# A change to a kernel

A Trainium2 kernel in raw Bass. Each change is traced through the code before it is run; then its result is given, and at the end why.

## The inputs

The reference program's inputs, by name, type and shape:

~~~text
x: float32 [16, 256, 256]
ctx_768: float32 [16, 77, 192]
mask_BxS2_bk0: bool [16, 77]
mask_BxS_bf1: bool [16, 256]
mask_BxS2_bf1: bool [16, 77]
L0_attn_W: float32 [256, 256]
L0_xattn_W_q: float32 [256, 512]
L0_xattn_W_k: float32 [192, 512]
L0_xattn_W_v: float32 [192, 512]
L0_xattn_W_o: float32 [512, 256]
L0_xattn_b_o: float32 [256]
L0_ffn_router_w: float32 [256, 8]
L0_ffn_router_b: float32 [8]
L0_ffn_W1: float32 [8, 256, 1024]
L0_ffn_b1: float32 [8, 1024]
L0_ffn_W2: float32 [8, 1024, 256]
L0_ffn_b2: float32 [8, 256]
L1_attn_ln1_g: float32 [256]
L1_attn_ln1_b: float32 [256]
L1_attn_ln2_g: float32 [256]
L1_attn_ln2_b: float32 [256]
L1_attn_time_mix_k: float32 [256]
L1_attn_time_mix_v: float32 [256]
L1_attn_time_mix_r: float32 [256]
L1_attn_time_decay: float32 [256]
L1_attn_time_first: float32 [256]
L1_attn_Wk: float32 [256, 256]
L1_attn_Wv: float32 [256, 256]
L1_attn_Wr: float32 [256, 256]
L1_attn_Wo: float32 [256, 256]
L1_attn_cmix_k: float32 [256]
L1_attn_cmix_r: float32 [256]
L1_attn_Wck: float32 [1024, 256]
L1_attn_Wcv: float32 [256, 1024]
L1_attn_Wcr: float32 [256, 256]
L1_xattn_Wq: float32 [256, 128]
L1_xattn_Wk: float32 [192, 128]
L1_xattn_Wv: float32 [192, 256]
L1_xattn_W_film_in: float32 [256, 512]
L1_xattn_b_film_in: float32 [512]
L1_xattn_W_film_out: float32 [256, 512]
L1_xattn_b_film_out: float32 [512]
L1_xattn_g_norm_in: float32 [256]
L1_xattn_b_norm_in: float32 [256]
L1_xattn_g_norm_out: float32 [256]
L1_xattn_b_norm_out: float32 [256]
L1_xattn_g_ffn: float32 [256]
L1_xattn_b_ffn: float32 [256]
L1_xattn_W1: float32 [256, 1024]
L1_xattn_b1: float32 [1024]
L1_xattn_W2: float32 [1024, 256]
L1_xattn_b2: float32 [256]
L1_xattn_log_dt: float32 [256]
L1_xattn_A_re: float32 [256, 64]
L1_xattn_A_im: float32 [256, 64]
L1_xattn_C_re: float32 [256, 64]
L1_xattn_C_im: float32 [256, 64]
L1_xattn_D_skip: float32 [256]
L1_xattn_mod_gate: float32 []
L1_ffn_weights: float32 [256, 256]
L1_ffn_scale: float32 [256]
L1_ffn_bias: float32 [256]
~~~

## The kernel

This version passes the check below. Parts that the changes do not touch are left out, as marked.

~~~python
from contextlib import ExitStack
import numpy as np
import concourse.bass as bass
from concourse import mybir
F32 = mybir.dt.float32
I32 = mybir.dt.int32
U32 = mybir.dt.uint32
U8 = mybir.dt.uint8
ALU = mybir.AluOpType
ACT = mybir.ActivationFunctionType
AX = mybir.AxisListType
P = 128
B, S, D = 16, 256, 256
KD = D // P
NT = B * S // P
# ... lines 16 to 22 left out
    engine.sem_inc(s["settled"], 1)
# ... lines 24 to 30 left out
def semaphores(nc, ctx, prefix, names):
    return groups(nc, ctx, (prefix, names))[0]
# ... lines 33 to 51 left out
        last = nc.vector.bn_stats(st[:, t, :], x)
# ... lines 53 to 56 left out
        last = nc.vector.bn_aggr(mv[:, t, :], st[:, t, :])
# ... lines 58 to 66 left out
def past(engine, sem, i):
    if i >= 0:
        engine.wait_ge(sem, i + 1)
def attention_and_router(nc, args, X, k, hot, xs_dram, chunks, cxT, cxU, sent, scattered):
    WINDOW, KEYS = 64, 192
    J, C, H, DH, E = 77, 192, 8, 64, 8
# ... lines 73 to 75 left out
    with ExitStack() as ctx:
        def sb(name, shape, dt=F32):
            return ctx.enter_context(nc.sbuf_tensor("A_" + name, shape, dt))
        def ps(name, shape):
            return ctx.enter_context(nc.psum_tensor("A_" + name, shape, F32))
# ... lines 81 to 84 left out
        rw, rb, number = sb("rw", [P, KD, E]), sb("rb", [P, E]), sb("number", [P, E])
# ... lines 86 to 119 left out
        def x_of(i):
            return X[:, 2 * i:2 * i + 2, :]
# ... lines 122 to 157 left out
        def _(pool):
# ... lines 159 to 173 left out
            def rstd(s, mv, var, out, i):
                pool.wait_ge(s["aggr"], i + 1)
                nc.gpsimd.tensor_scalar(var[:], mv[:, :, 1], EPS, None, ALU.add).then_inc(s["var"], 1)
                pool.wait_ge(s["var"], i + 1)
                nc.gpsimd.tensor_tensor(out[:], var[:], k["minus_half"][:], ALU.pow).then_inc(s["rstd"], 1)
# ... lines 179 to 212 left out
        def _(dve):
            ve = nc.vector
            def stats(s, st, mv, x, i):
                for t in range(2):
                    last = ve.bn_stats(st[:, t, :], x[:, t, :])
                last.then_inc(s["stats"], 1)
                dve.wait_ge(s["stats"], i + 1)
                for t in range(2):
                    last = ve.bn_aggr(mv[:, t, :], st[:, t, :])
                last.then_inc(s["aggr"], 1)
            def apply(s, mv, rs, x, h, i):
                dve.wait_ge(s["rstd"], i + 1)
                for t in range(2):
                    last = ve.tensor_scalar(h[:, t, :], x[:, t, :], mv[:, t, 0:1], rs[:, t:t + 1],
                                            ALU.subtract, ALU.mult)
                last.then_inc(s["h"], 1)
# ... lines 229 to 391 left out
        def _(act):
# ... lines 393 to 400 left out
            def queries(i, half):
                act.wait_ge(b[("q01", "q23")[half]], i + 1)
                ac.activation(qTB[:, 2 * half:2 * half + 2, :], p_qa[:, half, :].rearrange("p (m q) -> p m q", m=2),
                              ACT.Copy, scale=float(DH) ** -0.5).then_inc(b[("qT01", "qT23")[half]], 1)
            def queries_A(i):
                act.wait_ge(a["qp"], i + 1)
                ac.activation(qTA[:], p_qo[:], ACT.Copy).then_inc(a["qT"], 1)
# ... lines 408 to 416 left out
            def values(i):
                act.wait_ge(b["v"], i // 2 + 1)
                for parity, bank in ((0, p_out[0:J, :]), (1, p_turn[0:J].rearrange("p a b -> p (a b)"))):
                    ac.activation(v[:, parity, :], bank, ACT.Copy).then_inc(b["vcopy"], 1)
            def turned_probs_A(i):
                act.wait_ge(a["prTp"], i + 1)
                ac.activation(prTA[:], p_A[:], ACT.Copy).then_inc(a["prT"], 1)
# ... lines 424 to 441 left out
            def turned_probs_B(i, t):
                act.wait_ge(b[f"T{t}"], i + 1)
                src = p_qa if t == 0 else p_s
                ac.activation(prTB[:, :, t, :], src[0:J].rearrange("j a (c q) -> j (a c) q", q=P),
                              ACT.Copy).then_inc(b[f"prT{t}"], 1)
# ... lines 447 to 456 left out
            ac.activation(cxe[:, :, 1, :], cx[:, :, P:C], ACT.Copy).then_inc(ld["cxe"], 1)
# ... lines 458 to 492 left out
        def _(pe):
            te = nc.tensor
# ... lines 495 to 547 left out
            def scores_A(i):
                pe.wait_ge(a["qT"], i + 1)
# ... lines 550 to 589 left out
            def attend_A(i):
                pe.wait_ge(a["prT"], i + 1)
                pe.wait_ge(a["qT"], i + 1)
# ... lines 593 to 649 left out
            for n in range(B + 4):
# ... lines 651 to 656 left out
                if n == 3:
                    pe.wait_ge(ld["rw"], 32)
# ... lines 659 to 699 left out
def place_rows(nc, args, hot, place, owner, source, W2, loaded, sent, E, BLOCKS):
    with ExitStack() as ctx:
        def sb(name, shape, dt=F32):
            return ctx.enter_context(nc.sbuf_tensor("R_" + name, shape, dt))
        tot, row = sb("tot", [P, E]), sb("row", [P, NT, E])
# ... lines 705 to 709 left out
        c = semaphores(nc, ctx, "Rc", "number counts step place owner")
# ... lines 711 to 755 left out
def expert_blocks(nc, args, k, owner, source, xs_dram, ys_dram, W2, loaded, scattered, E, F, BLOCKS, X, y, ahead, lw, folded_film,
# ... lines 757 to 759 left out
    with ExitStack() as ctx:
        def sb(name, shape, dt=F32):
            return ctx.enter_context(nc.sbuf_tensor("F_" + name, shape, dt))
        def ps(name, shape):
            return ctx.enter_context(nc.psum_tensor("F_" + name, shape, F32))
        xs, b1, b2 = sb("xs", [P, XB, D]), sb("b1", [P, 2, FB]), sb("b2", [P, 2, D])
        st, mv = sb("st", [P, 6]), sb("mv", [P, 2])
        var, rstd = sb("var", [P, 1]), sb("rstd", [P, 1])
# ... lines 768 to 777 left out
        gate = sb("gate", [P, 1])
# ... lines 779 to 790 left out
        row = spare[0:1, 3840:4864]
# ... lines 792 to 810 left out
        def _(sp):
# ... lines 812 to 847 left out
            def store_film():
                sp.wait_ge(c["row"], 1)
                sp.dma_start(folded_row, row).then_inc(c["out"], 16)
                sp.wait_ge(c["fold"], 1)
                sp.dma_start(folded_film, Wvf).then_inc(c["out"], 16)
            def turn_kernel():
# ... lines 854 to 861 left out
                sp.dma_start(KT, kdram.rearrange("(k p) d -> p k d", p=P)).then_inc(c["again"], 16)
# ... lines 863 to 909 left out
        def _(pool):
            for i in range(BLOCKS):
# ... lines 912 to 914 left out
                nc.gpsimd.tensor_tensor(rstd[:], var[:], k["minus_half"][:, 0:1], ALU.pow).then_inc(s["rstd"], 1)
        @block.vector
        def _(dve):
            ve = nc.vector
            def stats(i):
                dve.wait_ge(dma[f"xs{i % XB}"], 16 * (i // XB + 1))
                ve.bn_stats(st[:], xs[:, i % XB, :]).then_inc(s["stats"], 1)
                dve.wait_ge(s["stats"], i + 1)
                ve.bn_aggr(mv[:], st[:]).then_inc(s["aggr"], 1)
            def normalise(i):
                dve.wait_ge(s["rstd"], i + 1)
# ... lines 926 to 950 left out
            def fold_row():
# ... lines 952 to 958 left out
                ve.tensor_tensor(row[:, 0:D], row[:, 0:D], g_in[0:1, :], ALU.mult).then_inc(c["row"], 1)
# ... lines 960 to 1045 left out
            def add_skip():
                dve.wait_ge(c["again"], 16)
# ... lines 1048 to 1106 left out
        def _(act):
# ... lines 1108 to 1127 left out
            def keep_film(kb):
                act.wait_ge(c["vf"], kb + 1)
                nc.scalar.activation(Wvf[:, kb, :].rearrange("p (a f) -> p a f", a=2), p_k2, ACT.Copy,
                                     scale=gate[:, 0:1]).then_inc(c["copied"], 1)
# ... lines 1132 to 1154 left out
                    last = nc.tensor.transpose(p_hT[:, kb * P:(kb + 1) * P], h[:, kb * P:(kb + 1) * P], k["ident"][:])
# ... lines 1156 to 1225 left out
def latest(engine, *users):
    for sem, i in users:
        if 0 <= i < B:
            engine.wait_ge(sem, i + 1)
            return
def mixing_and_state_space(nc, args, k, place, ys_dram, cxT, cxU, out, ahead, lw, folded_film, folded_row, spectrum_in):
    J, C, H, DH, DM = 77, 192, 4, 32, 4 * D
# ... lines 1233 to 1238 stand in the diff
    ROWS = ("L1_xattn_g_norm_out", "L1_xattn_b_norm_out", "L1_xattn_b2", "L1_ffn_bias")
    with ExitStack() as ctx:
        def sb(name, shape, dt=F32):
            return ctx.enter_context(nc.sbuf_tensor("E_" + name, shape, dt))
        def ps(name, shape):
            return ctx.enter_context(nc.psum_tensor("E_" + name, shape, F32))
        w = {"sign": sb("sign", [P, KD, D]), "scale": sb("scale", [P, D]), "Wvf": sb("Wvf", [P, 2, 4 * D]),
             "VW": sb("VW", [J + 1, 4 * D])}
        fourier = {"fwd": sb("fwd", [P, 2 * P]), "spec": sb("spec", [P, 4, D])}
        inv, Wq, Wk = sb("inv", [P, 2, P]), sb("Wq", [P, KD, P]), sb("Wk", [P, 2, P])
# ... lines 1249 to 1254 stand in the diff
        rowb = {n: sb(n, [P, D]) for n in ROWS}
        col = {n: ahead[n] for n in COLUMNS}
# ... lines 1257 to 1259 left out
        X = sb("X", [P, 2 * RING, D])
# ... lines 1261 to 1267 left out
        L1, L2, LE, L3, L4, L6 = (norm(n) for n in ("1", "2", "E", "3", "4", "6"))
        v2D, rsD, v2E, rsE = (sb(n, [P, 2]) for n in ("v2D", "rs2D", "v2E", "rs2E"))
        hD, n1D, x1 = sb("hD", [P, 2, 2, D]), sb("n1D", [P, 2, D]), sb("x1", [P, 2, D])
        mix, mixB = sb("mix", [P, 3, KD, S]), sb("mixB", [P, 2, 3, KD, S])
        cmix, cmixB = sb("cmix", [P, 2, KD, S]), sb("cmixB", [P, 2, 2, KD, S])
        diff, ex4 = sb("diff", [P, KD, S]), sb("ex4", [P, 4, KD, S])
        val, gate = sb("val", [P, KD, S]), sb("gate_", [P, KD, S])
# ... lines 1275 to 1283 left out
        am, amT = sb("am", [P, 2, J]), sb("amT", [J + 1, S])
        fo, tB = sb("fo", [P, 2, D]), sb("tB", [P, 4, D])
        tA, tC, tD = sb("tA", [P, 4, D]), u[:], x1[:]
        n3, xb = sb("n3", [P, 2, D]), sb("xb", [P, 2, D])
        ob = tB[:, 0:2]
        p_T, p_Y = ps("pT", [P, 2, 256]), ps("pY", [P, 2, 256])
        p_K, p_U, p_S = ps("pK", [P, 4, 256]), ps("pU", [P, 4, 256]), ps("pS", [P, 2, 512])
        row = {n: rowb[n][:].unsqueeze(1).to_broadcast([P, 2, D]) for n in ROWS}
        d = semaphores(nc, ctx, "D", "init cols ag1 rs1 rsD h n1 T1 mA mB mix kp vp rp diff val gate r4 r123 ppn ex "
                       "num den inv rw state op x1 ag2 rs2 n2 xx1")
# ... lines 1294 to 1300 stand in the diff
        block = ctx.enter_context(nc.Block())
# ... lines 1302 to 1307 stand in the diff
            return p_U[:].rearrange("p q d -> p (q d)").rearrange("p (a f) -> p a f", a=2) if b % 2 else p_S[:]
        @block.sync
        def _(sp):
# ... lines 1311 to 1334 left out
            def load_context(j):
                if j >= 2:
                    sp.wait_ge(e["fp1"], j - 1)
                sp.dma_start(VW[j % 2][0:J, :], vw_dram[j % 2, J * (j // 2):J * (j // 2) + J]).then_inc(cw[f"vw{j % 2}"], 16)
# ... lines 1339 to 1344 left out
            load_context(0)
            load_context(1)
# ... lines 1347 to 1358 stand in the diff
            steps = 0
            def chained(instruction):
                nonlocal steps
                steps += 1
                instruction.then_inc(step["pool"], 1)
# ... lines 1364 to 1370 stand in the diff
                        out=X[:, n % (2 * RING), :], out_offset=None, in_=ys_dram,
                        in_offset=bass.IndirectOffsetOnAxis(ap=place[:, n:n + 1].bitcast(U32), axis=0)
                    ).then_inc(fet[f"x{t % RING}"], 16)
            def rstd(aggr, L, sem, i, users):
                pool.wait_ge(aggr, i + 1)
                for user in users:
                    past(pool, user, i - 1)
                chained(g.tensor_scalar(L["var"][:], L["mv"][:, :, 1], EPS, None, ALU.add))
                chained(g.tensor_scalar(L["nm"][:], L["mv"][:, :, 0], -1.0, None, ALU.mult))
                settled()
                chained(g.tensor_tensor(L["rs"][:], L["var"][:], k["minus_half"][:], ALU.pow))
                settled()
                g.tensor_tensor(L["nmr"][:], L["nm"][:], L["rs"][:], ALU.mult).then_inc(sem, 1)
# ... lines 1384 to 1400 left out
            def state(t):
# ... lines 1402 to 1411 left out
                g.tensor_tensor(aa[:], aa[:], ex4[:, 3], ALU.add).then_inc(d["state"], 1)
            def add_norm_bias(i):
                pool.wait_ge(e["h"], i + 1)
                pool.wait_ge(e["agE"], i + 1)
                g.tensor_tensor(x_of(i), x_of(i), row["L1_xattn_b_norm_out"], ALU.add).then_inc(f["Xb"], 1)
            def add_b2(i):
                pool.wait_ge(e["xt"], i + 1)
                past(pool, f["x"], i - 1)
                g.tensor_tensor(xb[:], fo[:], row["L1_xattn_b2"], ALU.add).then_inc(e["xb"], 1)
            def add_x1(t):
                pool.wait_ge(d["x1"], t + 1)
                pool.wait_ge(d["h"], t + 1)
                g.tensor_tensor(x_of(t), x_of(t), x1[:], ALU.add).then_inc(d["xx1"], 1)
# ... lines 1425 to 1430 stand in the diff
            g.memset(pp[:], -1e38).then_inc(d["init"], 1)
# ... lines 1432 to 1436 left out
            g.memset(amT[64:J + 1, :], 1.0).then_inc(d["init"], 1)
# ... lines 1438 to 1442 left out
                pool.wait_ge(d["init"], 7 + hd)
# ... lines 1444 to 1470 stand in the diff
        def _(dve):
            v = nc.vector
            steps = 0
            def chained(instruction):
                nonlocal steps
                steps += 1
                instruction.then_inc(step["dve"], 1)
            def settled():
                dve.wait_ge(step["dve"], steps)
            def stats(L, x, sem):
                for a in range(2):
                    last = v.bn_stats(L["st"][:, a, :], x[:, a, :])
                chained(last)
                settled()
                for a in range(2):
                    last = v.bn_aggr(L["mv"][:, a, :], L["st"][:, a, :])
                last.then_inc(sem, 1)
# ... lines 1488 to 1507 left out
            def stats_1(t):
                dve.wait_ge(fet[f"x{t % RING}"], 32 * (t // RING + 1))
                past(dve, d["rsD"], t - 1)
                stats(L1, x_of(t), d["ag1"])
            def add_mix(t):
                dve.wait_ge(d["mA"], t + 1)
                past(dve, d["mB"], t - 1)
                v.tensor_tensor(mix[:], mix[:], mixB[:, (t + 1) % 2], ALU.add).then_inc(d["mix"], 1)
            def difference(t):
# ... lines 1517 to 1519 left out
                v.tensor_tensor(diff[:], pp[:], p_K[:, 0:2], ALU.subtract).then_inc(d["diff"], 1)
            def new_maximum(t):
                dve.wait_ge(d["r4"], t + 1)
                dve.wait_ge(d["diff"], t + 1)
                v.tensor_tensor(pp[:], p_K[:, 0:2], ex4[:, 3], ALU.add).then_inc(d["ppn"], 1)
            def numerator(t):
# ... lines 1526 to 1529 left out
                v.tensor_tensor(num[:], ex4[:, 0], aa[:], ALU.mult).then_inc(d["num"], 1)
# ... lines 1531 to 1534 left out
            def denominator(t):
                settled()
                v.tensor_tensor(ex4[:, 0], ex4[:, 0], ex4[:, 1], ALU.add).then_inc(d["den"], 1)
            def invert(t):
                dve.wait_ge(d["den"], t + 1)
                v.reciprocal(ex4[:, 0], ex4[:, 0]).then_inc(d["inv"], 1)
            def gated(t):
# ... lines 1542 to 1544 left out
                dve.wait_ge(d["gate"], t + 1)
                v.scalar_tensor_tensor(out=num[:], in0=gate[:], scalar=1.0, in1=num[:], op0=ALU.add,
                                       op1=ALU.mult).then_inc(d["rw"], 1)
            def residual(t):
# ... lines 1549 to 1551 left out
                v.scalar_tensor_tensor(out=x1[:], in0=p_Y[:], scalar=0.5, in1=hD[:, t % 2], op0=ALU.mult,
                                       op1=ALU.add).then_inc(d["x1"], 1)
                dve.wait_ge(d["x1"], t + 1)
# ... lines 1555 to 1571 left out
            def keys(j):
                past(dve, e["sc"], j - 1)
                chained(v.tensor_scalar(vbias[:], vmask[:, j, :], 1.0, 1e30, ALU.subtract, ALU.mult))
                dve.wait_ge(e["qT"], j + 1)
# ... lines 1576 to 1616 left out
            def film(j, t):
# ... lines 1618 to 1620 left out
                chained(v.tensor_tensor(u[:, t, :], u[:, t, :], p_S[:, 0, 0:D], ALU.mult))
                settled()
                v.tensor_tensor(u[:, t, :], u[:, t, :], p_S[:, 0, D:2 * D], ALU.add).then_inc(e["u"], 1)
                dve.wait_ge(e[f"fo{t}"], j + 1)
                v.tensor_tensor(hE[:, j % 2, t, :], hE[:, j % 2, t, :], p_S[:, 1, D:2 * D], ALU.add).then_inc(e["hs"], 1)
            def spectrum(i):
# ... lines 1627 to 1633 stand in the diff
                    v.tensor_tensor(dst, p_U[:], fourier["spec"][:, part:part + 1, :].to_broadcast([P, 4, D]), ALU.mult)
                for part, dst in ((2, tC), (3, tD)):
# ... lines 1636 to 1638 left out
                if i >= LAST:
                    dve.wait_ge(e["tAB"], i + 1)
                    chained(v.tensor_tensor(tB[:, 2:4], tB[:, 2:4], tD, ALU.add))
                    chained(v.tensor_tensor(tA[:, 2:4], tA[:, 2:4], tC, ALU.add))
                    settled()
# ... lines 1644 to 1654 left out
            def add_network(p):
                dve.wait_ge(e["ffp"], 2 * p + 2)
                dve.wait_ge(e["xb"], p + 1)
                v.tensor_tensor(xb[:], p_Y[:], xb[:], ALU.add).then_inc(f["xf"], 1)
                dve.wait_ge(f["xf"], p + 1)
                stats(L4, xb, f["ag4"])
            def norm_out(p):
                dve.wait_ge(f["rs4"], p + 1)
                dve.wait_ge(f["Xb"], p + 1)
                gO = rowb["L1_xattn_g_norm_out"]
                for a in range(2):
                    chained(v.scalar_tensor_tensor(out=xb[:, a, :], in0=xb[:, a, :], scalar=L4["mv"][:, a, 0:1], in1=gO[:],
                                                   op0=ALU.subtract, op1=ALU.mult))
                for a in range(2):
                    dve.wait_ge(step["dve"], steps - 1 + a)
# ... lines 1670 to 1677 stand in the diff
                    dve.wait_ge(f["out"], 16 * p)
                v.tensor_tensor(ob, p_U[:, 2:4], row["L1_ffn_bias"], ALU.add).then_inc(f["z"], 1)
            def bounded(p):
                dve.wait_ge(f["z"], p + 1)
                chained(v.tensor_scalar(ob, ob, 100.0, -100.0, ALU.min, ALU.max))
                settled()
                v.tensor_tensor(ob, ob, x_of(p), ALU.add).then_inc(f["ob"], 1)
            def sign_and_scale():
                sign = w["sign"][:]
# ... lines 1687 to 1691 left out
                v.tensor_tensor(sign, sign, w["scale"][:].unsqueeze(1).to_broadcast([P, KD, D]),
                                ALU.mult).then_inc(f["sign"], 1)
# ... lines 1694 to 1699 left out
            for n in range(B + 4):
                t, c, j, i, p = n, n - 1, n - 2, n - 3, n - 4
                if n == 1:
                    dve.wait_ge(d["init"], 10)
# ... lines 1704 to 1717 stand in the diff
                    scores(j)
                if 0 <= c < B:
# ... lines 1720 to 1734 stand in the diff
                    gated(t)
                if 0 <= c < B:
# ... lines 1737 to 1744 left out
                    average(j)
                if t + 2 < B:
# ... lines 1747 to 1754 stand in the diff
                    keys(c)
        @block.scalar
        def _(act):
            a_ = nc.scalar
            steps = 0
            def chained(instruction):
                nonlocal steps
                steps += 1
                instruction.then_inc(step["act"], 1)
            def settled():
                act.wait_ge(step["act"], steps)
            def apply(L, x, y, sem):
                for a in range(2):
                    last = a_.activation(y[:, a, :], x[:, a, :], ACT.Identity, bias=L["nmr"][:, a:a + 1],
                                         scale=L["rs"][:, a:a + 1])
                last.then_inc(sem, 1)
            def again(h, y, r, sem):
# ... lines 1772 to 1802 left out
            def values(t):
# ... lines 1804 to 1806 left out
                a_.activation(val[:], p_K[:, 2:4], ACT.Copy).then_inc(d["val"], 1)
            def gates(t):
                act.wait_ge(d["rp"], t + 1)
                a_.activation(gate[:], p_Y[:], ACT.Tanh, scale=0.5).then_inc(d["gate"], 1)
# ... lines 1811 to 1823 left out
            def exps_D(t):
# ... lines 1825 to 1827 left out
                a_.activation(ex4[:], ex4[:], ACT.Exp, scale=-1.0).then_inc(d["ex"], 1)
# ... lines 1829 to 1832 left out
            def gate_channel(t):
                act.wait_ge(z["rr"], t + 1)
                past(act, z["x"], t - 1)
                a_.activation(gate2[:], p_Y[:], ACT.Tanh, scale=0.5).then_inc(z["gate2"], 1)
# ... lines 1837 to 1840 left out
            def square(t, half):
# ... lines 1842 to 1844 left out
                a_.activation(part, part, ACT.Square).then_inc(z[f"kk{half}"], 1)
# ... lines 1846 to 1855 left out
            def turned(sem, to, i):
                act.wait_ge(sem, i + 1)
                a_.activation(xT[:], p_T[:], ACT.Copy).then_inc(to, 1)
            def queries(j):
                act.wait_ge(e["qk"], j + 1)
                past(act, e["kTz"], j - 1)
                a_.activation(qkT[:], p_T[:].rearrange("p a q -> p (a q)")[:, 0:S + J], ACT.Copy).then_inc(e["qT"], 1)
# ... lines 1863 to 1869 left out
            def keep_context(*batches):
                for b in batches:
# ... lines 1872 to 1875 left out
                    a_.activation(held[0:count, b % 2, :].rearrange("j (a f) -> j a f", a=2), context_bank(b)[0:count],
                                  ACT.Copy).then_inc(e["vc"], 1)
            def average(j):
# ... lines 1879 to 1881 left out
                a_.activation(amT[0:J, :], p_T[0:J, 0, :], ACT.Copy).then_inc(e["amT"], 1)
            def film(j, t):
                past(act, e["xb"], j - 1)
                act.wait_ge(e[f"fp{t}"], j + 1)
                a_.activation(fo[:, t, :], p_S[:, 1, 0:D], ACT.Copy).then_inc(e[f"fo{t}"], 1)
# ... lines 1887 to 1895 left out
            def gelu(i, half):
                for bank in range(2):
                    act.wait_ge(e[f"gp{half}{bank}"], i + 1)
                    for q in (2 * bank, 2 * bank + 1):
                        fb = 4 * half + q
                        last = a_.activation(hid[:, fb, :], p_U[:, q, :], ACT.Gelu, bias=b1[:, fb:fb + 1])
                    last.then_inc(e[f"g{half}{bank}"], 1)
            def h_6(p):
                act.wait_ge(f["rs6"], p + 1)
# ... lines 1905 to 1910 stand in the diff
            n_1(0)
            act.wait_ge(d["cols"], 2)
# ... lines 1913 to 1916 left out
            for n in range(B + 4):
# ... lines 1918 to 1924 left out
                    gates(t)
                    falls(t)
# ... lines 1927 to 1938 stand in the diff
                if t + 1 < B:
# ... lines 1940 to 1956 left out
                if 0 <= i < B:
                    turned_3(i)
# ... lines 1959 to 1967 stand in the diff
                    average(j)
                if t < B:
# ... lines 1970 to 1985 left out
        def _(pe):
            te = nc.tensor
            def turn(x):
                for a in range(2):
                    for kb in range(KD):
                        last = te.transpose(p_T[:, kb, a * P:(a + 1) * P], x[:, a, kb * P:(kb + 1) * P], k["ident"][:])
                return last
            def rows_times(x, W, to):
                for a in range(2):
                    for kb in range(KD):
                        last = te.matmul(to[:, a, :], x[:, kb, a * P:(a + 1) * P], W[:, kb, :],
                                         start=kb == 0, stop=kb == KD - 1)
# ... lines 1998 to 2004 stand in the diff
                    for kb in range(KD):
                        last = te.matmul(to[:, o, :], Wkvr[:, m, kb, o * P:(o + 1) * P], mix[:, m, kb, :],
                                         start=kb == 0, stop=kb == KD - 1)
                return last
            def keys_D(n, t):
                pe.wait_ge(d["mix"], t + 1)
                latest(pe, (z["rl10"], n - 2), (d["ppn"], n - 1))
                mixed(0, p_K[:, 0:2]).then_inc(d["kp"], 1)
            def values_D(n, t):
                latest(pe, (z["rl11"], n - 2), (d["val"], n - 1))
                mixed(1, p_K[:, 2:4]).then_inc(d["vp"], 1)
# ... lines 2016 to 2018 left out
            def out_product(n, t):
                pe.wait_ge(d["rw"], t + 1)
                latest(pe, (z["g2"], n - 1), (d["gate"], n))
                rows_times(num, Wo, p_Y).then_inc(d["op"], 1)
# ... lines 2023 to 2026 left out
            def receptance(n, c):
                pe.wait_ge(z["cmix"], c + 1)
                latest(pe, (d["gate"], n), (f["xf"], n - 4), (d["x1"], n - 1))
                rows_times(cmix[:, 1], Wcr, p_Y).then_inc(z["rr"], 1)
            def channel(n, c, half):
                for bank in range(2):
                    if half:
                        pe.wait_ge(z[f"rl0{bank}"], c + 1)
# ... lines 2035 to 2041 left out
                    last.then_inc(z[f"kkp{half}{bank}"], 1)
# ... lines 2043 to 2056 left out
            def queries_keys(j):
# ... lines 2058 to 2062 left out
                te.matmul(p_T[:, 1, 0:J], Wk[rows, 1, :], cxU[rows, j % 2, j // 2, :], start=False, stop=True).then_inc(e["qk"], 1)
            def scores(j):
                pe.wait_ge(e["qT"], j + 1)
# ... lines 2066 to 2092 left out
            def film(j, t):
                if t == 0:
                    pe.wait_ge(e["amT"], j + 1)
# ... lines 2096 to 2110 left out
            def inverse(n, i):
                pe.wait_ge(e["Y"], 2 * i + 2)
                latest(pe, (z["gate2"], n - 1), (d["gate"], n), (f["xf"], n - 4))
                for a in range(2):
                    for part in range(2):
                        last = te.matmul(p_Y[:, a, :], inv[:, part, :], tA[:, 2 * a + part, :],
                                         start=part == 0, stop=part == 1)
# ... lines 2118 to 2124 stand in the diff
                    pe.wait_ge(e["n3T"], i + 1)
                    pe.wait_ge(e["tAB"], i + 1)
# ... lines 2127 to 2133 stand in the diff
                        for kb in range(KD):
                            last = te.matmul(p_U[:, q, :], W1[:, kb, fb * P:(fb + 1) * P], xT[:, kb, :],
                                             start=kb == 0, stop=kb == KD - 1)
                    last.then_inc(e[f"gp{half}{bank}"], 1)
            def network(n, i, a, first, end):
                if a == 0:
                    latest(pe, (d["x1"], n), (z["g2"], n - 1), (e["Yr"], n - 3))
                for fb in range(first, end):
                    if a == 0 and fb % 2 == 0:
                        pe.wait_ge(e[f"g{fb // 4}{fb // 2 % 2}"], i + 1)
                    last = te.matmul(p_Y[:, a, :], hid[:, fb, a * P:(a + 1) * P], W2[:, fb, :],
# ... lines 2145 to 2147 left out
            def turn_6(n, p):
                pe.wait_ge(f["h6"], p + 1)
                latest(pe, (z["cB"], n - 1), (e["qT"], n - 2), (e["amT"], n - 3), (e["n3T"], n - 4))
                turn(n3).then_inc(f["T6"], 1)
            def project(n, p):
# ... lines 2153 to 2158 stand in the diff
            pe.wait_ge(lw["kvr"], 48)
            for n in range(B + 4):
# ... lines 2161 to 2164 left out
                if n == 4:
                    pe.wait_ge(f["sign"], 1)
# ... lines 2167 to 2175 left out
                    receptance_D(n, t)
                if n == 0:
# ... lines 2178 to 2195 stand in the diff
                if n == 1:
                    context(8)
# ... lines 2198 to 2209 left out
                    out_product(n, t)
                if n == 0:
# ... lines 2212 to 2225 stand in the diff
                    film(j, 0)
# ... lines 2227 to 2230 left out
def build(nc, args, out):
    E, F = 8, 1024
    BLOCKS = (B * S + E * (P - 1)) // P
    FB = F // P
    with ExitStack() as ctx:
        def sb(name, shape, dt=F32):
            return ctx.enter_context(nc.sbuf_tensor(name, shape, dt))
        k = {"ident": sb("ident", [P, P]), "zero": sb("zero", [P, P]), "minus_half": sb("minus_half", [P, 2])}
# ... lines 2239 to 2244 left out
        lw = semaphores(nc, ctx, "Lw", "kvr columns masks rows first second third")
# ... lines 2246 to 2250 left out
        with ExitStack() as early:
# ... lines 2252 to 2255 left out
            sent = {"ones": early.enter_context(nc.sbuf_tensor("C_ones", [P, P], F32)),
                    "seen": seen,
                    "rank": early.enter_context(nc.sbuf_tensor("C_rank", [P, NT], F32))}
            loaded = list(semaphores(nc, early, "C", " ".join(f"w{e}" for e in range(E))).values())
            scattered = semaphores(nc, early, "Cx", "scattered")["scattered"]
# ... lines 2261 to 2298 left out
~~~

## The check

Each version is built for the chip and then run in the instruction-level simulator with its race detector on. The run must end, and the outputs must be finite and agree with the reference within bounds. A version can fail by a data race, a semaphore race, a deadlock, NaN or inf, wrong values, a read of memory that it has not written, or a refusal by the build. The simulator fills memory that was never written with NaN and refuses most reads of bytes that still belong to an earlier tile.

## Change 1, to the kernel above

~~~diff
--- before.py
+++ after.py
@@ -1233,6 +1233,7 @@
     FB = DM // P
     RING = 8
     LAST = B - 3
+    HELD = 4
     ROWS_OF_PARITY = B // 2 * J
     TILES = 2 * -(-ROWS_OF_PARITY // P)
     TAKEN = float(np.float32(-3e38))
@@ -1249,6 +1250,7 @@
         W1, W2 = sb("W1", [P, KD, DM]), sb("W2", [P, FB, D])
         held = W2[:].rearrange("p f d -> p (f d)").rearrange("p (s f) -> p s f", s=2)
         VW = (w["VW"][:], w["Wvf"][0:J + 1, 0, :])
+        held_x = nc.dram_tensor("held_x", (RING - HELD, S, D), F32).ap()
         vw_dram = nc.dram_tensor("context_film", (2, ROWS_OF_PARITY, 4 * D), F32).ap()
         Wkvr, Wo = ahead["Wkvr"], sb("Wo", [P, KD, D])
         Wck, Wcv, Wcr = sb("Wck", [P, KD, DM]), sb("Wcv", [P, FB, D]), sb("Wcr", [P, KD, D])
@@ -1294,7 +1296,8 @@
         z = semaphores(nc, ctx, "Dc", "T2 cA cB cmix rr gate2 kkp00 kkp01 kkp10 kkp11 rl00 rl01 rl10 rl11 kk0 kk1 vv0 vv g2 x")
         e = semaphores(nc, ctx, "E", "agE rsE rsE2 h n1 Th hT qk qT kTz scp sc nmx ex am amp amT vcp vc fp0 fp1 u hs "
                        "fo0 fo1 Up tAB Y yp Yr xt ag3 rs3 n3 T3 n3T gp00 gp01 gp10 gp11 g00 g01 g10 g11 ffp xb")
-        f = semaphores(nc, ctx, "Ef", "sign xf ag4 rs4 Xb x ag6 rs6 h6 T6 h6T zp z ob out")
+        f = semaphores(nc, ctx, "Ef", "sign xf ag4 rs4 Xb x ag6 rs6 h6 T6 h6T zp z ob out "
+                       "spilled again out0 out1 out2 out3")
         step = semaphores(nc, ctx, "Es", "dve pool act masks")
         cw = semaphores(nc, ctx, "Ec", "kept0 kept1 vw0 vw1 wide")
         fet = semaphores(nc, ctx, "Ex", " ".join(f"x{n}" for n in range(RING)))
@@ -1302,6 +1305,14 @@
         def x_of(t):
             a = 2 * (t % RING)
             return X[:, a:a + 2, :]
+        def last_x(q):
+            return x_of(q) if q >= RING else mixB[:, (q - HELD) // 3, (q - HELD) % 3]
+        def last_h(q):
+            return hD[:, q % 2]
+        def last_hT(q):
+            return (val, gate)[q % 2]
+        def last_out(q):
+            return ex4[:, q % 4]
         def context_rows(b):
             return slice(P * (b // 2), min(P * (b // 2) + P, ROWS_OF_PARITY))
         def context_bank(b):
@@ -1347,12 +1358,25 @@
             sp.dma_start(W2[:], args["L1_xattn_W2"].rearrange("(k p) o -> p k o", p=P)).then_inc(cw["wide"], 16)
             load_context(2)
             load_context(3)
-            for p in range(B):
-                sp.wait_ge(f["ob"], p + 1)
-                sp.dma_start(out[p].rearrange("(s p) d -> p s d", p=P), ob).then_inc(f["out"], 16)
-                if p + 4 < B:
-                    load_context(p + 4)
-            sp.wait_ge(f["out"], 16 * B)
+            for p in range(B - 4):
+                if p < HELD:
+                    sp.wait_ge(f["ob"], p + 1)
+                    sp.dma_start(out[p].rearrange("(s p) d -> p s d", p=P), ob).then_inc(f["out"], 16)
+                elif p < RING:
+                    sp.wait_ge(f["x"], p + 1)
+                    sp.dma_start(held_x[p - HELD].rearrange("(s p) d -> p s d", p=P), x_of(p)).then_inc(f["spilled"], 16)
+                load_context(p + 4)
+            sp.wait_ge(f["spilled"], 16 * (RING - HELD))
+            sp.wait_ge(d["mix"], B)
+            sp.wait_ge(d["mB"], B)
+            for q in range(HELD, RING):
+                sp.dma_start(last_x(q), held_x[q - HELD].rearrange("(s p) d -> p s d", p=P)).then_inc(f["again"], 16)
+            for q in range(HELD, B):
+                sp.wait_ge(f["ob"], q + 1)
+                sp.dma_start(out[q].rearrange("(s p) d -> p s d", p=P), last_out(q)).then_inc(f[f"out{q % 4}"], 16)
+            sp.wait_ge(f["out"], 16 * HELD)
+            for m in range(4):
+                sp.wait_ge(f[f"out{m}"], 16 * ((B - HELD) // 4))
         @block.gpsimd
         def _(pool):
             g = nc.gpsimd
@@ -1364,7 +1388,10 @@
             def settled():
                 pool.wait_ge(step["pool"], steps)
             def gather(t):
-                past(pool, f["ob"], t - RING)
+                if t - RING < HELD:
+                    past(pool, f["ob"], t - RING)
+                else:
+                    pool.wait_ge(f["spilled"], 16 * (t - RING - HELD + 1))
                 for a in range(2):
                     n = 2 * t + a
                     g.indirect_dma_start(
@@ -1425,6 +1452,8 @@
             def first(t):
                 rstd(d["ag1"], L1, d["rs1"], t, (d["h"],))
                 twice(L1, v2D, rsD, d["rsD"], t, (d["n1"],))
+            def last_rstd(q):
+                rstd(f["ag6"], L6, f["rs6"], q, (f["h6"],))
             gather(0)
             for x in (aa[:], bb[:], mixB[:, 1]):
                 g.memset(x, 0.0).then_inc(d["init"], 1)
@@ -1444,27 +1473,46 @@
             first(1)
             for n in range(B + 4):
                 t, c, i, p = n, n - 1, n - 3, n - 4
+                if n == B + 3:
+                    last_rstd(B - 2)
                 if 0 <= p < B:
                     rstd(f["ag4"], L4, f["rs4"], p, (f["x"],))
                 if n + 3 < B:
                     gather(n + 3)
-                if 0 <= p < B:
-                    rstd(f["ag6"], L6, f["rs6"], p, (f["h6"],))
+                if 0 <= p < HELD:
+                    last_rstd(p)
+                if n == B + 1:
+                    last_rstd(6)
+                if n == B + 2:
+                    last_rstd(8)
+                if n == B + 3:
+                    last_rstd(B - 1)
                 if 0 <= i < LAST:
                     spectrum(i)
                 if 0 <= i < B:
                     rstd(e["ag3"], L3, e["rs3"], i, (e["n3"],))
+                if n == B + 2:
+                    last_rstd(9)
                 if t < B:
                     state(t)
                 if 0 <= i < B:
                     add_norm_bias(i)
                     add_b2(i)
+                if n == B:
+                    last_rstd(4)
+                if n == B + 1:
+                    last_rstd(7)
+                if n == B + 2:
+                    for q in range(10, 14):
+                        last_rstd(q)
                 if 0 <= c < B:
                     rstd(e["agE"], LE, e["rsE"], c, (e["h"],))
                     twice(LE, v2E, rsE, e["rsE2"], c, (e["n1"],))
                 if t < B:
                     rstd(d["ag2"], L2, d["rs2"], t, (d["n2"],))
                     add_x1(t)
+                if n == B:
+                    last_rstd(5)
                 if t + 2 < B:
                     first(t + 2)
         @block.vector
@@ -1627,7 +1675,7 @@
                 dve.wait_ge(e["Up"], i + 1)
                 past(dve, e["yp"], i - 1)
                 if i >= 2:
-                    dve.wait_ge(f["out"], 16 * (i - 1))
+                    dve.wait_ge(f["out"], 16 * min(i - 1, HELD))
                 past(dve, d["xx1"], min(i + 2, B - 1))
                 past(dve, d["n2"], min(i + 2, B - 1))
                 for part, dst in ((0, tA[:]), (1, tB[:])):
@@ -1670,8 +1718,29 @@
                     last = v.scalar_tensor_tensor(out=x_of(p)[:, a, :], in0=xb[:, a, :], scalar=L4["rs"][:, a:a + 1],
                                                   in1=x_of(p)[:, a, :], op0=ALU.mult, op1=ALU.add)
                 last.then_inc(f["x"], 1)
-                dve.wait_ge(f["x"], p + 1)
-                stats(L6, x_of(p), f["ag6"])
+            def last_stats(q):
+                dve.wait_ge(f["x"], q + 1)
+                past(dve, f["rs6"], q - 1)
+                if HELD <= q < RING:
+                    dve.wait_ge(f["again"], 16 * (RING - HELD))
+                stats(L6, x_of(q) if q < HELD else last_x(q), f["ag6"])
+            def last_output(q):
+                dve.wait_ge(f["zp"], q + 1)
+                if q < HELD + 4:
+                    dve.wait_ge(d["state"], B)
+                    dve.wait_ge(d["rw"], B)
+                else:
+                    dve.wait_ge(f[f"out{q % 4}"], 16 * ((q - HELD) // 4))
+                y = last_out(q)
+                v.tensor_tensor(y, p_K[:, 2:4], row["L1_ffn_bias"], ALU.add).then_inc(f["z"], 1)
+                dve.wait_ge(f["z"], q + 1)
+                chained(v.tensor_scalar(y, y, 100.0, -100.0, ALU.min, ALU.max))
+                settled()
+                v.tensor_tensor(y, y, last_x(q), ALU.add).then_inc(f["ob"], 1)
+            def last_step(q):
+                if q - 3 >= HELD:
+                    last_output(q - 3)
+                last_stats(q)
             def output(p):
                 dve.wait_ge(f["zp"], p + 1)
                 if p:
@@ -1704,14 +1773,25 @@
                 if n == 3:
                     sign_and_scale()
                     dve.wait_ge(lw["third"], 64)
+                if n == B + 3:
+                    last_output(11)
+                    last_stats(14)
                 if 0 <= p < B:
                     add_network(p)
+                if n == B + 3:
+                    last_output(12)
                 if 0 <= i < B:
                     film(i, 1)
                 if t < B:
                     difference(t)
                 if 0 <= p < B:
                     norm_out(p)
+                if 0 <= p < HELD:
+                    last_stats(p)
+                if n == B + 3:
+                    last_stats(15)
+                    for q in (13, 14, 15):
+                        last_output(q)
                 if t < B:
                     new_maximum(t)
                 if 0 <= j < B:
@@ -1720,15 +1800,24 @@
                     add_channel_mix(c)
                 if 0 <= i < B:
                     spectrum(i)
+                if n == B + 1:
+                    last_step(6)
+                if n == B + 2:
+                    last_step(8)
                 if 0 <= j < B:
                     take(j, 0)
                     take(j, 1)
                 if 0 <= i < B:
                     scale_out(i)
+                if n == B + 2:
+                    for q in range(9, 14):
+                        last_step(q)
                 if t < B:
                     numerator(t)
-                if 0 <= p < B:
+                if 0 <= p < HELD:
                     output(p)
+                if n == B:
+                    last_step(4)
                 if t < B:
                     denominator(t)
                     invert(t)
@@ -1747,8 +1836,12 @@
                     stats_1(t + 2)
                 if t + 1 < B:
                     add_mix(t + 1)
-                if 0 <= p < B:
+                if 0 <= p < HELD:
                     bounded(p)
+                if n == B:
+                    last_step(5)
+                if n == B + 1:
+                    last_step(7)
                 if 0 <= j < B:
                     film(j, 0)
                 if 0 <= c < B:
@@ -1905,6 +1998,26 @@
                 past(act, e["T3"], p)
                 past(act, f["T6"], p - 1)
                 apply(L6, x_of(p), n3, f["h6"])
+            def last_turned(q):
+                act.wait_ge(f["T6"], q + 1)
+                if q < HELD + 2:
+                    act.wait_ge(d["state"], B)
+                    act.wait_ge(d["rw"], B)
+                else:
+                    act.wait_ge(f["zp"], q - 1)
+                a_.activation(last_hT(q)[:], p_K[:, 0:2], ACT.Copy).then_inc(f["h6T"], 1)
+            def last_norm(q):
+                act.wait_ge(f["rs6"], q + 1)
+                if q < HELD + 2:
+                    act.wait_ge(d["x1"], B)
+                else:
+                    act.wait_ge(f["T6"], q - 1)
+                apply(L6, last_x(q), last_h(q), f["h6"])
+            def last_step(q):
+                if q - 2 >= HELD:
+                    last_turned(q - 2)
+                if q - 1 >= HELD:
+                    last_norm(q - 1)
             act.wait_ge(lw["columns"], 16 * (len(COLUMNS) + 3))
             a_.activation(decay[:], col["time_decay"][:], ACT.Exp).then_inc(d["cols"], 1)
             h_1(0)
@@ -1927,12 +2040,25 @@
                 if 0 <= c < B:
                     channel_mixes_B(c)
                     gate_channel(c)
-                if 0 <= p < B:
+                if 0 <= p < HELD:
                     h_6(p)
+                if n == B + 1:
+                    last_step(6)
+                if n == B + 2:
+                    last_step(8)
+                    last_step(9)
+                if n == B + 3:
+                    last_turned(12)
+                    last_norm(13)
+                    last_turned(13)
+                    last_norm(14)
+                    last_turned(14)
+                    last_norm(15)
+                    last_turned(15)
                 if 0 <= c < B:
                     rectify(c, 0, 0)
                     rectify(c, 0, 1)
-                if 0 <= p < B:
+                if 0 <= p < HELD:
                     turned(f["T6"], f["h6T"], p)
                 if t < B:
                     exps_D(t)
@@ -1959,9 +2085,18 @@
                 if 0 <= j < B:
                     exps_E(j)
                     n_E(j)
+                if n == B + 2:
+                    last_step(10)
                 if 0 <= i < B:
                     gelu(i, 0)
                     gelu(i, 1)
+                if n == B:
+                    last_step(5)
+                if n == B + 1:
+                    last_step(7)
+                if n == B + 2:
+                    for q in (11, 12, 13):
+                        last_step(q)
                 if 0 <= c < B:
                     h_E(c)
                 if 0 <= j < B:
@@ -1998,7 +2133,7 @@
                 return last
             def turn_1(n, t):
                 pe.wait_ge(d["n1"], t + 1)
-                latest(pe, (f["h6T"], n - 4), (z["cB"], n - 1), (d["mB"], n))
+                latest(pe, (f["h6T"], n - 4 if n - 4 < HELD else -1), (z["cB"], n - 1), (d["mB"], n))
                 turn(n1D).then_inc(d["T1"], 1)
             def mixed(m, to):
                 for o in range(KD):
@@ -2118,7 +2253,7 @@
                 last.then_inc(e["yp"], 1)
             def turn_3(n, i):
                 pe.wait_ge(e["n3"], i + 1)
-                latest(pe, (d["mB"], n + 1), (f["h6T"], n - 4), (z["cB"], n - 1))
+                latest(pe, (d["mB"], n + 1), (z["cB"], n - 1), (e["qT"], n - 2), (e["amT"], n - 3))
                 turn(n3).then_inc(e["T3"], 1)
             def hidden(i, half):
                 if not half:
@@ -2127,7 +2262,7 @@
                 for bank in range(2):
                     if half:
                         pe.wait_ge(e[f"g0{bank}"], i + 1)
-                    elif bank:
+                    elif bank and i - 1 < HELD:
                         past(pe, f["z"], i - 1)
                     for q in (2 * bank, 2 * bank + 1):
                         fb = 4 * half + q
@@ -2153,6 +2288,28 @@
                 pe.wait_ge(f["h6T"], p + 1)
                 latest(pe, (e["tAB"], n - 3), (e["g11"], n - 4))
                 rows_times(xT, w["sign"], p_U[:, 2:4]).then_inc(f["zp"], 1)
+            def last_turn(q):
+                pe.wait_ge(f["h6"], q + 1)
+                if q == HELD:
+                    pe.wait_ge(z["rl10"], B)
+                else:
+                    pe.wait_ge(f["h6T"], q)
+                for a in range(2):
+                    for kb in range(KD):
+                        last = te.transpose(p_K[:, kb, a * P:(a + 1) * P], last_h(q)[:, a, kb * P:(kb + 1) * P], k["ident"][:])
+                last.then_inc(f["T6"], 1)
+            def last_project(q):
+                pe.wait_ge(f["h6T"], q + 1)
+                if q == HELD:
+                    pe.wait_ge(z["rl11"], B)
+                else:
+                    pe.wait_ge(f["z"], q)
+                rows_times(last_hT(q), w["sign"], p_K[:, 2:4]).then_inc(f["zp"], 1)
+            def last_step(q):
+                if q - 2 >= HELD:
+                    last_project(q - 2)
+                if q - 1 >= HELD:
+                    last_turn(q - 1)
             pe.wait_ge(lw["second"], 16)
             context(0, 1)
             turn_1(-1, 0)
@@ -2178,18 +2335,24 @@
                     context(2, 3)
                 if 0 <= i < B:
                     forward(i)
+                if n == B + 1:
+                    last_step(6)
+                if n == B + 2:
+                    last_step(8)
                 if 0 <= c < B:
                     receptance(n, c)
                     channel(n, c, 0)
-                if 0 <= p < B:
+                if 0 <= p < HELD:
                     turn_6(n, p)
                 if 0 <= c < B:
                     channel(n, c, 1)
                 if 0 <= i < B:
                     inverse(n, i)
+                if n == B + 2:
+                    last_step(9)
                 if t + 1 < B:
                     turn_1(n, t + 1)
-                if 0 <= p < B:
+                if 0 <= p < HELD:
                     project(n, p)
                 if n == 0:
                     context(4, 5)
@@ -2212,14 +2375,34 @@
                     context(6, 7)
                 if n == 1:
                     context(9)
+                if n == B + 2:
+                    last_step(10)
                 if 0 <= i < B:
                     hidden(i, 1)
+                    if n == B + 2:
+                        last_step(11)
                     network(n, i, 0, 0, FB)
+                    if n == B + 2:
+                        last_step(12)
                     network(n, i, 1, 0, FB // 2)
                 if 0 <= j < B:
                     turn_average(n, j)
                 if 0 <= i < B:
                     network(n, i, 1, FB // 2, FB)
+                if n == B:
+                    last_step(5)
+                if n == B + 1:
+                    last_step(7)
+                if n == B + 2:
+                    last_step(13)
+                if n == B + 3:
+                    last_project(12)
+                    last_turn(13)
+                    last_project(13)
+                    last_turn(14)
+                    last_project(14)
+                    last_turn(15)
+                    last_project(15)
                 if 0 <= c < B:
                     turn_E(n, c)
                 if 0 <= j < B:
~~~

### Trace

1. The hunks, in order.
   - HELD = 4. New DRAM tensor `held_x` (4, 256, 256). New semaphores `spilled`, `again`, `out0` to `out3`.
   - Views: `last_x` (mixB for q 4..7, X for 8..15), `last_h` (hD), `last_hT` (val/gate), `last_out` (ex4).
   - sync: outputs 0..3 as before, X of 4..7 spilled to DRAM, read back into mixB, outputs 4..15 sent from ex4.
   - gpsimd: `gather` waits on `spilled` for t >= 12; the L6 rstd calls are placed anew.
   - vector: the `out` wait in `spectrum` is capped; `last_stats` and `last_output` are added and placed.
   - scalar: `last_turned`, `last_norm` and their places.
   - tensor: waits of `turn_1`, `turn_3` and `hidden`; `last_turn` and `last_project` on p_K.

2. Shapes of the views. mixB is [P, 2, 3, KD, S]. q = 4, 5, 6 give (0,0), (0,1), (0,2) and q = 7 gives (1,0), each [P, 2, 256], the shape of an X slot. hD[:, q % 2], val, gate and ex4[:, q % 4] are also [P, 2, 256]. p_K holds four rows of 1 KiB, so p_K[:, 0:2] and p_K[:, 2:4] are separate 2 KiB banks. Vector and scalar may read them and only TensorE writes them. The shapes agree.

3. Is mixB free when the read-back lands? sync waits `d["mix"]` >= 16, reached when `add_mix(15)` has read mixB, and `d["mB"]` >= 16 for the last mix products. It also waits `spilled` >= 64, all four DRAM writes. `last_stats(q)` for 4..7 waits `again` >= 64, the full sum of four transfers, so no partial count is taken. These accesses are ordered.

4. hD, val, gate, ex4. `last_norm(4)` and `(5)` wait `d["x1"]` >= 16, which covers `residual(15)` reading hD. From q = 6 on, `T6` >= q-1 says that turn q-2 has finished with the slot. `last_turned` waits `state` and `rw` for q 4 and 5, then `zp` >= q-1, which is project q-2. `last_output(4..7)` waits `state` and `rw` at 16. `last_output(8)` waits `out0` >= 16, and q = 12 waits 32. Each such semaphore has at most one transfer in flight, because the slot's next write waits for the previous store. No overlap shows here.

5. PSUM. `last_turn(4)` waits `rl10` >= 16, later ones `h6T` >= q. `last_project(4)` waits `rl11` >= 16, later ones `z` >= q, which the read of p_K by `last_output(q-1)` raises. For p_T, `turn_3` drops `h6T`. At n = 4..7 the later mB(n+1) read is waited for instead; at n = 17 it takes qT(15) and at n = 18 amT(15). The exact order around `queries_keys` is left out. For p_U, once p >= 4 no project writes it, so dropping the `z` wait in `hidden` removes only a dead wait.

6. `spectrum(i)` waits `out` >= 16*min(i-1, 4). ob aliases tB[:, 0:2] and is stored only for p = 0..3. i = 4 asks 48 (stores 0, 1, 2; store 3 is issued later), i = 5 asks 64, and i = 15 asks 64. This is right.

7. Can the tail deadlock? At n = 16, vector `last_step(4)` gives ag6 = 5, gpsimd gives rs6 = 5, scalar `last_step(5)` norms 4, TensorE turns 4, gpsimd `last_rstd(5)` waits h6 >= 5. At n = 18, TensorE `last_step(10)` needs h6T 9 and h6 10. Scalar `last_step(10)` stands before gelu and needs rs6 10; gpsimd `last_rstd(9)` follows rstd of ag3(15), whose producing line on vector is left out. TensorE `last_step(11)` follows `hidden(15, 1)`, so scalar's gelu before its `last_step(11)` can run. At n = 19 `last_rstd(14)` needs ag6 15 from `last_stats(14)`, after `last_output(11)`, whose project 11 is in `last_step(13)` at n = 18. The printed chain closes.

8. The X slots. `gather(t)` for t = 8..11 waits `ob` >= t-7, as before. For t = 12 it waits `spilled` >= 16, t = 13 waits 32, t = 14 waits 48, t = 15 waits 64. The intent is that spill 4 has been read out of slot 4 before gather 12 overwrites it. Does 16 identify spill 4?

9. The issue side on sync:
   `sp.wait_ge(f["x"], p + 1)`, then `sp.dma_start(held_x[p - HELD]..., x_of(p)).then_inc(f["spilled"], 16)`, then `load_context(p + 4)`.
   Spill 4 goes out at f["x"] = 5 (n = 8), spill 5 at f["x"] = 6 (n = 9). Between them stands only `load_context(8)`, which waits `e["fp1"]` >= 7, a film count. Nothing on sync waits for `spilled` >= 16 before spill 5 is issued.

10. Could another engine supply the missing order? f["x"] = 6 comes from `norm_out(5)`, which waits rs4 >= 6 and Xb >= 6. In trip n = 9 gpsimd runs `rstd(f["ag4"], ..., 5)` first and only then `gather(12)` with its `spilled` wait. So rs4 = 6 precedes the wait, and Xb = 6 was made at n = 8. Vector may therefore raise f["x"] to 6 and sync may issue spill 5 while spill 4 is unfinished and gpsimd still waits at 16. For spill 6, f["x"] = 7 needs rs4 = 7, after `gather(12)` in program order, so it is behind the 16 wait but again not behind the 32 wait of `gather(13)`.

11. Effect. The Trainium skill's page on DMA says that engines finish independently, that completion is not FIFO per issuing engine, and that two transfers in flight on one semaphore can fill each other's count. Say spill 4 has given 14 increments and spill 5 has given 2: `spilled` is 16, and `gather(12)` starts writing slot 4 while parts of spill 4 still read it. The wait can thus be met by different increments. The new output stores use four semaphores for this reason; the spills share one. The same pairing holds for 5/6 at 32 and 6/7 at 48. Only the 64 total is unambiguous.

12. Weighing. The tail's order, views and banks close on printed lines; the ag3 producer and the order of `queries_keys` are unseen. The fault that stands is the intermediate `spilled` wait at 16, 32 and 48. It is possible by ordering rather than certain in value, since spill 4 normally has a whole trip to finish. A race check that looks at ordering is expected to report it as a semaphore race, before any wrong value. The remaining doubt is whether the simulator treats successive transfers of one queue as ordered.

Verdict before the run: it fails with a semaphore race (chance of passing: 27 in 100).

### Result

The version failed with a semaphore race.

~~~text
SemaphoreRace: SP (I-12908) increments semaphore 220:Ef_spilled from 16 to 32 and is not ordered after Pool (I-13754)'s wait for it >= 16, which can be met by SP (I-12904) (incremented it to 16) and also by this update: on hardware the wait may pass after either.
~~~

## Trying a fix

Steps 9 to 11 found this: SP's I-12908 is spill 5, I-12904 spill 4, and Pool's I-13754 the `spilled` wait at 16 in `gather(12)`. Each spill after the first needs a `spilled` wait on `sp` before its issue; that orders all three pairs without another semaphore.

~~~diff
--- before.py
+++ after.py
@@ -1365,4 +1365,6 @@
                 elif p < RING:
                     sp.wait_ge(f["x"], p + 1)
+                    if p > HELD:
+                        sp.wait_ge(f["spilled"], 16 * (p - HELD))
                     sp.dma_start(held_x[p - HELD].rearrange("(s p) d -> p s d", p=P), x_of(p)).then_inc(f["spilled"], 16)
                 load_context(p + 4)
~~~

Spills 5, 6 and 7 now start only after 16, 32 and 48 have arrived, so every increment is ordered after those an earlier threshold counts. The new waits need only transfers already issued, so they add no cycle, and no semaphore or memory is added. The main risk is a fault hidden behind this one: the p_T order around `queries_keys` or a left-out wait in the tail. The printed order otherwise closes. Chance of passing: 77 in 100.

The patched version passed the check.

The pass confirms that `sp.wait_ge(f["spilled"], 16 * (p - HELD))` removes the reported race and adds no deadlock; the patched version was not run on a chip. The patch cures the fault. It gives up the overlap of successive spills. "Each spill after the first needs" such a wait is too strong: a semaphore for each spill, matched in `gather` and before the read-back, would do as well.

## Why change 1 failed

The deciding rule: an increment that a wait did not count is safe when it is ordered after the wait, or after the increments that the wait counted. The check enforces it, and the Trainium skill's DMA page gives the reason: with two transfers in flight on one semaphore, early completions of the later one can fill the earlier one's count. On a chip, if the two overlap, `gather(12)` could overwrite X slot 4 while spill 4 still reads it (inferred, not run).

Before the change, `gather` waited only for `ob`, which vector raises. The shared `out` stays safe because `output` waits `16 * p` before `ob` is rewritten, so the next store cannot be issued earlier.

The trace in hindsight. The verdict before the run was right. Steps 8 to 11 decided it, and step 10 was the crucial one: the sixth `rs4` precedes `gather(12)`, so spill 5 is not held behind the wait. The message names the pair 4/5; the pairs 5/6 and 6/7 follow from the same lines, but were not reported. Step 5's "instead" is a slip: at n = 4..7 `latest` took `(d["mB"], n + 1)` first before the change too, so dropping `h6T` from `turn_3` changed no wait there. Step 11's "for this reason" guesses at intent, and step 12's "normally has a whole trip to finish" is an estimate without figures. Steps 5 and 7 rest partly on left-out lines, around `queries_keys` and the producer of `ag3`; the pass of the patched version clears them for the simulator. The message settles step 12's doubt: issue on one queue alone did not count as order between the transfers.

To carry over. When several DMAs raise one semaphore and another engine waits for an intermediate multiple of 16, check that each next DMA is issued only after that wait has passed, or after the earlier DMAs have completed. Follow the issue condition back through the other engines' program order, as `rs4` was followed here.
